# A change to a kernel

A Trainium2 kernel in raw Bass. Each change is traced through the code before it is run; then its result is given, and at the end why.

## The inputs

The reference program's inputs, by name, type and shape:

~~~text
x: float32 [4, 512, 512]
fside_BxS2xS2_0: float32 [4, 512, 512]
ctx_1024: float32 [4, 512, 256]
L0_attn_q_weight: float32 [512, 512]
L0_attn_k_weight: float32 [512, 512]
L0_attn_v_weight: float32 [512, 512]
L0_attn_o_weight: float32 [512, 512]
L0_attn_q_bias: float32 [512]
L0_attn_k_bias: float32 [512]
L0_attn_v_bias: float32 [512]
L0_attn_o_bias: float32 [512]
L0_ffn_router_w: float32 [8, 512]
L0_ffn_w1: float32 [2048, 512]
L0_ffn_b1: float32 [2048]
L0_ffn_w2: float32 [512, 2048]
L0_ffn_b2: float32 [512]
~~~

## The kernel

This version passes the check below. Parts that the changes do not touch are left out, as marked.

~~~python
from contextlib import ExitStack
import concourse.bass as bass
from concourse import mybir
F32, BF16, F16, U32 = mybir.dt.float32, mybir.dt.bfloat16, mybir.dt.float16, mybir.dt.uint32
ALU, ACT, AX = mybir.AluOpType, mybir.ActivationFunctionType, mybir.AxisListType
RMAX = bass.bass_isa.ReduceOp.max
P = 128
B, S, D = 4, 512, 512
T = B * S
NT = T // P
CT = D // P
HEADS, DH = 32, 16
CHUNK = 64
NC = T // CHUNK
GH = 4
NG = HEADS // GH
NI = B * NG
# ... lines 18 to 24 stand in the diff
HALVES = ((0, 0), (0, 1), (1, 0))
E, CAP, FF = 8, 128, 2048
SLOTS = E * CAP
ST = SLOTS // P
FT = FF // P
FFH = D // 2
# ... lines 31 to 39 stand in the diff
    def __call__(self, ins):
        self.n += 1
        ins.then_inc(self.sem, 1)
        self.eng.wait_ge(self.sem, self.n)
def decoder_kernel(nc, x, fside, ctxw, wq, wk, wv, wo, wt, brows, router, w1, b1, w2, b2, out):
    ctx = ExitStack()
    with ctx:
        def sb(name, shape, dt=F32):
            return ctx.enter_context(nc.sbuf_tensor(name, shape, dt))
        def sem(name):
            return ctx.enter_context(nc.semaphore(name))
        def dram(name, shape, dt=F32):
            return nc.dram_tensor(name, shape, dt, kind="Internal").ap()
        slab = [sb(f"slab{i}", [P, 8192]) for i in range(5)]
        X = slab[0][:, :].rearrange("p (t d) -> p t d", d=D)
# ... lines 55 to 62 stand in the diff
        WTMP = slab[4][:, 6144:8192].rearrange("p (o d) -> p o d", o=CT)
        V = slab[4][:, :].rearrange("p (b g k c) -> p b g k c", b=B, g=NG, k=KB)
        DGI = slab[2][:, 5120:7168].rearrange("p (m d) -> p m d", d=D)
        DGS = slab[2][:, 4096:5120].rearrange("p (m d) -> p m d", d=D)
        SWI = slab[3][:, 6144:7680].rearrange("p (m d) -> p m d", d=D)
# ... lines 68 to 75 stand in the diff
        DIN = (D, FFH)
        def tiles(n, lo, width, dt=F32):
            a = slab[n][:, lo:lo + (width * 4 if dt == F32 else width * 2)]
# ... lines 79 to 118 left out
        HB = sb("HB", [P, 4, D])
        SWV, SWO = sb("SWV", [P, D]), sb("SWO", [P, D])
        identf, ones = sb("identf", [P, P]), sb("ones", [P, P])
        identb = sb("identb", [P, P], BF16)
# ... lines 123 to 127 left out
        ve, rstd, half = sb("ve", [P, NT]), sb("rstd", [P, NT]), sb("half", [P, NT])
        sw, swi, wamax = sb("sw", [P, 4, CT]), sb("swi", [P, 4, CT]), sb("wamax", [P, CT])
        brow = sb("brow", [4, D])
# ... lines 131 to 133 left out
        small = {n: sb(n, [P, CT * NC]) for n in ("mx", "mn", "cbias", "cmax", "ind", "pw", "inv", "pws", "sc")}
        tm, tmaxb, s0, s0i = sb("tm", [P, NC]), sb("tmaxb", [P, NC]), sb("s0", [P, NC]), sb("s0i", [P, NC])
        s0col = sb("s0col", [P, NT])
# ... lines 137 to 146 stand in the diff
        lsc = [small["sc"][:, 2 * CT * c:2 * CT * (c + 1)].rearrange("p (a i) -> p a i", a=2) for c in range(2)]
        lin = [small["inv"][:, 2 * CT * c:2 * CT * (c + 1)].rearrange("p (a i) -> p a i", a=2) for c in range(2)]
# ... lines 149 to 190 left out
        WBANK = (0, 1, 6, 7)
        b2row = WOT[:, 0]
# ... lines 193 to 199 stand in the diff
        CBT = small["mn"][:, :].rearrange("p (c n) -> p c n", c=CT)
        DEN = dram("denominators", [NI * GH, S])
        BCN = B * CT * (S // CHUNK)
        def bc(ap):
            return ap.unsqueeze(2).broadcast_to([P, ap.shape[1], CHUNK])
        def by_chain(ap):
            return ap.rearrange("p (a b t) -> p a b t", a=2, b=2)
        def by_chunk(ap):
# ... lines 208 to 214 stand in the diff
        x_in = [sem(f"x_in{b}") for b in range(B)]
        w_in = [sem(f"w_in{m}") for m in range(4)]
        b_in, wt_in, dgi_ready, hot_ready, swi_ready, swi_out = (
            sem(n) for n in ("b_in", "wt_in", "dgi_ready", "hot_ready", "swi_ready", "swi_out"))
        hot_mm, dgo_ready = sem("hot_mm"), sem("dgo_ready")
        dve_own, pool_own = sem("dve_own"), sem("pool_own")
        consts = sem("consts")
        sw_ready, w_scaled, wi_ready, wb_tr, wb_out = (
            sem(n) for n in ("sw_ready", "w_scaled", "wi_ready", "wb_tr", "wb_out"))
        ve_ready, rstd_ready, rows_ready, rows_tr, rows_out = (
            sem(n) for n in ("ve_ready", "rstd_ready", "rows_ready", "rows_tr", "rows_out"))
        tm_ready, tmax_ready, qs_ready, q_dve, q_act, q_step = (
# ... lines 227 to 237 stand in the diff
        mrow_in = [sem("mrow_in0"), sem("mrow_in1")]
        st_ready, probs, vst_ready, pv_done, cx_copied = (
            sem(n) for n in ("st_ready", "probs", "vst_ready", "pv_done", "cx_copied"))
        cx_out = [sem("cx_out0"), sem("cx_out1")]
        den_in = [sem("den_in0"), sem("den_in1")]
        rd_ready, rb_mm = sem("rd_ready"), sem("rb_mm")
        norm_done = sem("norm_done")
        o_mm, o_scaled, x1_done = (sem(n) for n in ("o_mm", "o_scaled", "x1_done"))
        lw_in = [sem(f"lw_in{n}") for n in range(4)]
# ... lines 247 to 258 left out
        sq_ready, b1_ready, f_mm, f_sum, f_top, f_scales, wt_lo, x_lo, gelu_done, hid_lo = (
            sem(n) for n in ("sq_ready", "b1_ready", "f_mm", "f_sum", "f_top", "f_scales", "wt_lo", "x_lo", "gelu_done", "hid_lo"))
        f1_mm, gelu_out, f2_mm, y_ready, y_out = (sem(n) for n in ("f1_mm", "gelu_out", "f2_mm", "y_ready", "y_out"))
        def steps(eng, body):
            for i in range(RING):
                body(i, i)
            with eng.Fori(1, NI // RING - 1) as n:
                for r in range(RING):
                    body(n * RING + r, r)
            for i in range(NI - RING, NI):
# ... lines 269 to 297 stand in the diff
        block = ctx.enter_context(nc.Block())
        @block.sync
        def _(sp):
# ... lines 301 to 303 left out
            def load_x(b):
                sp.dma_start(X[:, 4 * b:4 * b + 4], x[b].rearrange("(t p) d -> p t d", p=P)).then_inc(x_in[b], 16)
# ... lines 306 to 311 left out
            sp.dma_start(brow[:, :], brows).then_inc(b_in, 16)
            for m in (2, 3):
                sp.wait_ge(wi_ready, m - 1)
                load_w(m)
# ... lines 316 to 352 stand in the diff
                for h in range(GH):
                    p0 = 64 * (r % 2) + DH * h
                    dst = CTX[p0:p0 + DH, g] if isinstance(i, int) else slab[1][p0:p0 + DH, bass.ds((i - r % 2) * (S // 2), S)]
                    sp.dma_start(dst, CXS[32 * h:32 * h + DH, r % 2]).then_inc(cx_out[r % 2], 16)
# ... lines 357 to 363 stand in the diff
                if not (isinstance(i, int) and i == 0):
                    send_context(i - 1, (r - 1) % RING)
# ... lines 366 to 370 left out
            for c in cx_out:
                sp.wait_ge(c, 5 * 16 * (NI // 2))
            sp.dma_start(DENS[ROWS_A:P], DEN[ROWS_A:P]).then_inc(den_in[1], 16)
            sp.wait_ge(pv_done, KB * NI)
            for n in range(LSTEPS):
                if n >= 4:
                    sp.wait_ge(l_wq, n - 3)
                src = (fside, ctxw)[layer(n)][batch(n)]
# ... lines 379 to 395 left out
        def _(pool):
# ... lines 397 to 420 left out
            def quantise(k):
                pool.wait_ge(tm_ready, k)
                nc.gpsimd.partition_all_reduce(tmaxb[:, :], tm[:, :], P, RMAX).then_inc(tmax_ready, 1)
            pool.wait_ge(consts, 3)
# ... lines 425 to 439 stand in the diff
                wait(pool, pv_done, KB * (i - 1))
                src = slab[4][:, bass.ds(i * (KB * 64), KB * 64)].rearrange("p (k h j) -> p k h j", k=KB, h=GH)
# ... lines 442 to 444 left out
                if isinstance(i, int) and i in (EARLY, EARLY + 1):
                    n = 64 * (i - EARLY)
                    nc.gpsimd.tensor_copy(SPREAD.rearrange("p (r j) -> p r j", j=DH)[:, n:n + 64],
                                          identf[:, n:n + 64].unsqueeze(2).broadcast_to([P, 64, DH])).then_inc(consts, 1)
# ... lines 449 to 505 left out
        def _(dve):
# ... lines 507 to 525 left out
            def norm(k):
# ... lines 527 to 529 left out
                for t in range(NT):
                    if t >= 4:
                        dve.wait_ge(rows_tr, NT * (k - 1) + t - 3)
                    nc.vector.tensor_scalar(HB[:, t % 4], X[:, t], mv[:, t, 0:1], rstd[:, t:t + 1],
                                            ALU.subtract, ALU.mult).then_inc(rows_ready, 1)
            def extremes(b):
                lo, hi = b * BCN // B, (b + 1) * BCN // B
# ... lines 537 to 543 stand in the diff
                own(nc.vector.tensor_scalar(flat["cbias"], flat["sc"], 0.5, None, ALU.mult))
                own(nc.vector.tensor_tensor(flat["mx"], flat["mx"], flat["cbias"], ALU.subtract))
                own(nc.vector.tensor_tensor(flat["mn"], flat["cbias"], flat["mn"], ALU.subtract))
                own(nc.vector.tensor_tensor(flat["cmax"], flat["mx"], flat["mn"], ALU.max))
                nc.vector.tensor_reduce(tm[:, :].rearrange("p (b n) -> p b n", b=B),
# ... lines 549 to 554 stand in the diff
                def four(ap):
# ... lines 556 to 578 left out
                for n, m in enumerate(((0, 1, 2), (3,))[k - 1]):
                    ins = nc.vector.tensor_scalar(pick[n].rearrange("p (b g n) -> p b g n", b=B, g=4),
                                                  s0i[0:4, :].rearrange("p (b n) -> p b n", b=B).unsqueeze(2).broadcast_to(
                                                      [4, B, 4, NC // B]), identf[0:4, m:m + 1], None, ALU.mult)
                ins.then_inc(cbt_ready, 1)
# ... lines 584 to 609 stand in the diff
            dve.wait_ge(hot_mm, 2)
            nc.vector.tensor_copy(hot[:, :], PS[:, 7, :]).then_inc(hot_ready, 1)
            nc.vector.tensor_copy(below[:, :], PS[:, 6, 0:2]).then_inc(hot_ready, 1)
            for b in range(B):
                dve.wait_ge(x_in[b], 16)
# ... lines 615 to 676 stand in the diff
            for n in range(B * CT):
                if n == 0:
                    dve.wait_ge(den_in[0], 16)
                    nc.vector.reciprocal(RECIP[0:ROWS_A], DENS[0:ROWS_A]).then_inc(rd_ready, 1)
                if n == 2 * CT:
                    dve.wait_ge(den_in[1], 16)
                    nc.vector.reciprocal(RECIP[ROWS_A:P], DENS[ROWS_A:P]).then_inc(rd_ready, 1)
                dve.wait_ge(rb_mm, n + 1)
                nc.vector.tensor_tensor(CTX[:, n], CTX[:, n], PS[:, NORM_BANKS[n]], ALU.mult).then_inc(norm_done, 1)
# ... lines 686 to 694 stand in the diff
            for t in range(NT):
# ... lines 696 to 919 left out
        def _(pe):
# ... lines 921 to 963 left out
            def chunk_bias(k, first, banks):
# ... lines 965 to 971 left out
                ins.then_inc(cb_ready, 1)
            pe.wait_ge(swi_out, 1)
            pe.wait_ge(wt_in, 64)
# ... lines 975 to 986 stand in the diff
                    b = 2 * half + q
# ... lines 988 to 990 left out
                    if u == q == 0:
                        pe.wait_ge(cbp_ready, 1)
                    ins = nc.tensor.matmul(PS[:, qk_banks(u) + q, :], CBP[32 * b:32 * b + PARTS, m, P * o:P * o + P],
                                           hot[32 * b:32 * b + PARTS, :], start=False, stop=True)
                ins.then_inc(qk_mm, 1)
                if u >= 2:
                    pe.wait_ge(v_scaled, u - 1)
                for i in range(CT):
# ... lines 999 to 1031 stand in the diff
                for h in range(GH):
                    ins = nc.tensor.matmul(PS[32 * h:32 * h + 32, 6, :], VST[:, r % 2, k, h, :], PROB[:, k, h, :],
                                           start=k == 0, stop=k == KB - 1)
# ... lines 1035 to 1058 stand in the diff
            def spread(lo, hi):
                for n in range(lo, hi):
                    early = n < ROWS_A * DH // P
# ... lines 1062 to 1079 stand in the diff
            spread(sum(SPREADS.values()), B * CT)
            pe.wait_ge(norm_done, B * CT)
            pe.wait_ge(dgo_ready, 1)
# ... lines 1083 to 1091 stand in the diff
                    nc.tensor.matmul(PS[:, t % 4, :], QT[:, t // 4, i, P * (t % 4):P * (t % 4) + P], WB[:, 3, i], start=i == 0,
# ... lines 1093 to 1099 stand in the diff
            def turn_maxima(n):
# ... lines 1101 to 1114 left out
            def turn(n, k):
                c = chain(n)
                ps = PS[:, 4 * c + 2 * (1 - k):4 * c + 2 * (1 - k) + 2].rearrange("p a b -> p (a b)").bitcast(BF16)
# ... lines 1118 to 1208 left out
        def _(act):
# ... lines 1210 to 1230 left out
            def quantise(k):
                lo, hi = Q_DVE, Q_DVE + Q_ACT
                a, _ = quantised(lo, hi)
                act.wait_ge(qs_ready, k)
                for bias, scale in ((small["ind"], None), (None, small["inv"])):
                    for q in range(lo, hi):
                        part, _ = quantised(q, q + 1)
                        nc.scalar.activation(part, part, ACT.Identity, bias=bias[:, q:q + 1] if bias else rnd[:, 0:1],
                                             scale=scale[:, q:q + 1] if scale else 1.0).then_inc(q_step, 1)
                    count_q[0] += hi - lo
                    act.wait_ge(q_step, count_q[0])
                nc.scalar.activation(a, a, ACT.Identity, bias=rnd[:, 1:2]).then_inc(q_step, 1)
                count_q[0] += 1
                act.wait_ge(q_step, count_q[0])
                for q in range(lo, hi):
                    part, _ = quantised(q, q + 1)
                    ins = nc.scalar.activation(QTF[:, CHUNK * q:CHUNK * q + CHUNK], part, ACT.Copy,
                                               scale=small["pws"][:, q:q + 1])
                ins.then_inc(q_act, 1)
# ... lines 1250 to 1260 left out
            act.wait_ge(swi_ready, 3)
            nc.scalar.activation(SWI, PS[:, 0:3], ACT.Copy).then_inc(swi_out, 1)
            for n, row in enumerate((SWV, SWO)):
# ... lines 1264 to 1293 stand in the diff
            act.wait_ge(swi_ready, 4)
            nc.scalar.activation(SWIO, PS[:, 6, :], ACT.Copy).then_inc(swi_out, 1)
# ... lines 1296 to 1300 left out
            for n in range(LSTEPS):
                c, a = chain(n), layer(n)
                act.wait_ge(l_scale, n + 1)
                for t in range(4):
                    nc.scalar.activation(LW[c][a][:, t], LW[c][a][:, t], ACT.Identity, bias=rnd[:, 0:1],
                                         scale=lin[c][:, 1, t:t + 1]).then_inc(l_scaled, 1)
# ... lines 1307 to 1312 left out
                for k, dst in enumerate((LXT, LWT)):
                    ps = PS[:, 4 * c + 2 * (1 - k):4 * c + 2 * (1 - k) + 2].rearrange("p a b -> p (a b)").bitcast(BF16)
# ... lines 1315 to 1340 left out
            for n in range(2 * FT):
# ... lines 1342 to 1345 left out
                nc.scalar.activation(HB[:, n % 4], PS[:, n % 4], ACT.Gelu, bias=b1col[:, j:j + 1],
                                     scale=fback1).then_inc(gelu_done, 1)
# ... lines 1348 to 1351 left out
def kernel(**inputs):
# ... lines 1353 to 1357 left out
    arrays, args = {}, []
# ... lines 1359 to 1365 stand in the diff
    laid["weights_turned"] = _np.stack([_np.asarray(laid[f"L0_attn_{name}_weight"]).T for name in "qkvo"])
# ... lines 1367 to 1375 left out
~~~

## The check

Each version is built for the chip and then run in the instruction-level simulator with its race detector on. The run must end, and the outputs must be finite and agree with the reference within bounds. A version can fail by a data race, a semaphore race, a deadlock, NaN or inf, wrong values, a read of memory that it has not written, or a refusal by the build. The simulator fills memory that was never written with NaN and refuses most reads of bytes that still belong to an earlier tile.

## Change 1, to the kernel above

~~~diff
--- before.py
+++ after.py
@@ -18,7 +18,6 @@
 KB = S // P
 QMAX = 7.0
 ROUND = 12582912.0
-TWO_ONES = 1.0 + 0x3F80 / 2.0 ** 23
 LN_EPS = 1e-5
 W_TOP, H_TOP = 2.0 ** 14, 2.0 ** 15
 X_NORM = 23.0
@@ -31,9 +30,13 @@
 EPS = 1e-6
 Q8 = 127.0
 RING = 4
-MROW = 96
-Q_PARTS = (0, 0, 0, 1, 1, 2)
-K_PARTS = (0, 1, 2, 0, 1, 0)
+MROW = 48
+Q_PARTS = (0, 0, 1)
+K_PARTS = (0, 1, 0)
+LOW = 64
+ROW_UNIT = 2.0 ** 12
+QK_TOP = 2.0 ** 12
+QK_BOUND = 1400.0 * QMAX
 class Own:
     def __init__(self, eng, sem):
         self.eng, self.sem, self.n = eng, sem, 0
@@ -55,8 +58,8 @@
         HT = slab[1][:, :].rearrange("p (b c t) -> p b c t", b=B, c=CT)
         QT = slab[2][:, 0:4096].bitcast(BF16).rearrange("p (b c t) -> p b c t", b=B, c=CT)
         QTF = slab[2][:, 0:4096].bitcast(BF16)
-        XF = [slab[2][:, 4096:6144], slab[2][:, 6144:8192], slab[1][:, 6144:8192]]
-        SPLIT = slab[1][:, 0:6144].bitcast(BF16).rearrange("p (r s t) -> p r s t", r=2, s=3)
+        XF = [slab[3][:, 1024 * n:1024 * n + 1024] for n in range(1, 4)]
+        SPLIT = slab[3][:, 4096:7168].bitcast(F16).rearrange("p (r s t) -> p r s t", r=3, s=2)
         WT3 = slab[3][:, 0:6144].rearrange("p (m i o) -> p m i o", m=3, i=CT)
         WR = slab[4][:, 0:4096].rearrange("p (r o d) -> p r o d", r=2, o=CT)
         WI = slab[4][:, 4096:6144].bitcast(BF16).rearrange("p (r o d) -> p r o d", r=2, o=CT)
@@ -68,8 +71,9 @@
         CBP = slab[3][:, 0:768].bitcast(BF16).rearrange("p (m d) -> p m d", d=D)
         DGO, SWIO = slab[4][:, 4352:4864], slab[4][:, 4864:5376]
         CBPO = slab[4][:, 4096:4352].bitcast(BF16)
-        QP = slab[2][:, 0:4096].bitcast(BF16).rearrange("p (r h q) -> p r h q", r=RING, h=GH)
-        KP = slab[2][:, 4096:8192].bitcast(BF16).rearrange("p (r h q) -> p r h q", r=RING, h=GH)
+        QP = slab[2][:, 4096:6144].bitcast(F16).rearrange("p (r h q) -> p r h q", r=RING, h=2)
+        KP = slab[2][:, 6144:8192].bitcast(F16).rearrange("p (r h q) -> p r h q", r=RING, h=2)
+        identh = slab[2][:, 0:64].bitcast(F16)
         PROB = slab[3][:, :].rearrange("p (k h q) -> p k h q", k=KB, h=GH)
         CTX = slab[1][:, :].rearrange("p (g q) -> p g q", q=S)
         H2 = slab[1][:, :].rearrange("p (t d) -> p t d", d=D)
@@ -137,10 +141,12 @@
         AQ = sb("AQ", [P, 2, CT, NC])
         CBY = HB[:, 0:3]
         NM = SWV[:, 144:144 + 16 * RING].rearrange("p (r n) -> p r n", r=RING)
-        MS = SWV[:, 128:144].bitcast(BF16)
-        MT = SWV[0:32, 0:128].bitcast(BF16).rearrange("p (a q) -> p a q", a=2)
+        MS = SWV[:, 128:144].bitcast(F16)
+        MS_PARTS = MS.rearrange("p (a c n) -> p c a n", a=2, c=2)
+        MT = SWV[0:32, 0:128].bitcast(F16).rearrange("p (a q) -> p a q", a=2)
         rnd = sb("rnd", [P, 4])
         below = rnd[:, 2:4]
+        bound, bounds, qk_scale = sb("bound", [P, 4]), sb("bounds", [P, 4]), sb("qk_scale", [P, 4])
         lr, ls, lsi = sb("lr", [P, CT]), sb("ls", [P, CT]), sb("lsi", [P, CT])
         roots = small["mx"][:, 2 * CT:4 * CT].rearrange("p (a i) -> p a i", a=2)
         lmax = small["mx"][:, 0:2 * CT].rearrange("p (a i) -> p a i", a=2)
@@ -193,7 +199,7 @@
         YR = WOT[:, 1:3]
         PS = ctx.enter_context(nc.psum_tensor("PS", [P, 8, 512], F32))
         WTRB = PS[:, 4:6, :].rearrange("p a b -> p (a b)").bitcast(BF16).rearrange("p (i o) -> p i o", i=CT)
-        QKS = [dram(f"{n}_split", [3, NI, GH * DH, S], BF16) for n in "qk"]
+        QKS = [dram(f"{n}_split", [3, NI, 2 * DH, 2, S], F16) for n in "qk"]
         METAD = dram("slot_tokens", [SLOTS, 4])
         pick = [small[n][0:4, :] for n in ("mx", "cmax", "pw")]
         CBX = [t.rearrange("p (c r) -> p c r", c=CT) for t in (slab[3][:, 7680:8192], slab[4][:, 5376:5888])]
@@ -208,7 +214,7 @@
             return ap.rearrange("p (n k) -> p n k", k=CHUNK)
         def over_channels(ap):
             return ap[:, :].rearrange("p (b c n) -> p c b n", b=B, c=CT)
-        Q_DVE, Q_ACT = 100, 28
+        Q_HALF, Q_DVE, Q_ACT = 64, 100, 28
         def quantised(lo, hi):
             a = slab[1][:, CHUNK * lo:CHUNK * hi]
             return a, by_chunk(a)
@@ -227,11 +233,11 @@
             sem(n) for n in ("tm_ready", "tmax_ready", "qs_ready", "q_dve", "q_act", "q_step"))
         cbt_ready, dg_ready, swrow_ready, cb_ready, cbp_ready, ab_ready = (
             sem(n) for n in ("cbt_ready", "dg_ready", "swrow_ready", "cb_ready", "cbp_ready", "ab_ready"))
-        qk_mm, qk_scaled, qk_h, qk_r, qk_m, qk_l = (
-            sem(n) for n in ("qk_mm", "qk_scaled", "qk_h", "qk_r", "qk_m", "qk_l"))
-        split_out = [sem("split_out0"), sem("split_out1")]
+        qk_mm, qk_scaled, qk_h, qk_l = (sem(n) for n in ("qk_mm", "qk_scaled", "qk_h", "qk_l"))
+        bound_ready, bounds_ready, scale_ready, kp_ready, identh_ready = (
+            sem(n) for n in ("bound_ready", "bounds_ready", "scale_ready", "kp_ready", "identh_ready"))
+        split_out = [sem(f"split_out{r}") for r in range(3)]
         v_mm, v_scaled = sem("v_mm"), sem("v_scaled")
-        at_ready = sem("at_ready")
         qk_in = [sem(f"qk_in{r}") for r in range(RING)]
         s_ready, s_free, ms_ready, mt_ready, mt_copied = (
             sem(n) for n in ("s_ready", "s_free", "ms_ready", "mt_ready", "mt_copied"))
@@ -269,29 +275,27 @@
                 body(i, i % RING)
         ORDER = [(0, 0), (1, 0), (0, 1), (1, 1), (2, 0), (2, 1), (3, 0), (3, 1)]
         DONE = {k: ORDER.index((k, 1)) for k in range(KB)}
-        FIRST, TURNED = 12, 8
-        TURN = [("S", 1 + (n + FIRST) // 16, (n + FIRST) % 16) for n in range(16)]
-        TURN.insert(TURNED, ("M", 1, 0))
-        LEAD = [(2 * s + (2 * s >= TURNED), 2 * s + 2 + (2 * s + 2 >= TURNED)) for s in range(8)]
-        SBANK = (0, 1, 7)
-        def previous(n):
-            n -= {0: 2, 1: 2, 2: 5}.get(n, 3)
-            return n % len(TURN), n // len(TURN)
-        NORM_BANKS = 3 * SBANK + (2, 3, 4, 5) + SBANK
+        FIRST = 7
+        TURN_STEP, TURN = 2, 6
+        SBANKS = (0, 2)
+        STBANK = (4, 5, 7)
+        def st_turn(t):
+            return t if t < TURN else t + 1
+        def st_bank(t):
+            return STBANK[st_turn(t) % 3]
+        NORM_BANKS = (0, 1, 2, 3, 0, 1, 2, 3) + STBANK + (0, 1, 2, 3, STBANK[0])
         SPREADS = {1: 1, 2: 1, 3: 1, 5: 1, 6: 1, 7: 1}
         def norm_banks(k):
             return 4 if k < 3 else 2
         def qk_banks(u):
             return 2 * (u % 3)
-        def xf(k):
-            return XF[(k + 1) % 3]
         def exists(j):
             return not isinstance(j, int) or 0 <= j < NI
-        def turns(i, lo=0, hi=len(TURN)):
+        def pairs(i, lo=0, hi=8):
             for n in range(lo, hi):
-                kind, ahead, m = TURN[n]
+                ahead, x = 1 + (n + FIRST) // 8, (n + FIRST) % 8
                 if exists(i + ahead):
-                    yield kind, i + ahead, m, n
+                    yield i + ahead, ahead, x, n
         def wait(eng, semaphore, value):
             if not isinstance(value, int) or value > 0:
                 eng.wait_ge(semaphore, value)
@@ -316,37 +320,36 @@
             for m in range(4):
                 sp.dma_start(WT3[:, m] if m < 3 else WOT[:, :, :], wt[m].rearrange("(i p) o -> p i o", p=P)).then_inc(wt_in, 16)
             def load_qk(i, r):
-                row = 0
-                for count in (3, 2, 1):
+                for a in range(2):
                     for m, dst in enumerate((QP, KP)):
-                        part = Q_PARTS[row // DH]
-                        src = QKS[m][part:part + 1] if m == 0 else QKS[m][0:count]
-                        src = src[:, bass.ds(i, 1)].rearrange("s a (j h) q -> j (s a) (h q)", h=GH)
-                        if m == 0:
-                            src = src.broadcast_to([DH, count, GH * S])
-                        sp.dma_start(dst[row:row + DH * count, r].rearrange("p h q -> p (h q)"),
+                        src = QKS[m][:, bass.ds(i, 1), DH * a:DH * a + DH].rearrange("s i j h q -> j (s i) (h q)")
+                        sp.dma_start(dst[LOW * a:LOW * a + MROW, r].rearrange("p h q -> p (h q)"),
                                      src).then_inc(qk_in[r], 16)
-                    row += DH * count
-            for k in range(8):
-                m, o = k % 2, k // 2
-                sp.wait_ge(qk_l, k + 1)
-                for s in range(3):
-                    sp.dma_start(QKS[m][s].rearrange("(b g) r q -> (g r) b q", b=B)[P * o:P * o + P],
-                                 SPLIT[:, k % 2, s].rearrange("p (b q) -> p b q", b=B)).then_inc(split_out[k % 2], 16)
-                if k == 5:
+            def store_split(u):
+                sp.wait_ge(qk_l, u + 1)
+                half, m, o = u // 8, u % 2, u % 8 // 2
+                for slot, part in enumerate((Q_PARTS, K_PARTS)[m]):
+                    sp.dma_start(QKS[m][slot].rearrange("(b g) x h q -> (g x h) b q", b=B)[P * o:P * o + P, 2 * half:2 * half + 2],
+                                 SPLIT[:, u % 3, part].rearrange("p (b q) -> p b q", b=2)).then_inc(split_out[u % 3], 16)
+            for u in range(NT):
+                store_split(u)
+                if u == 4:
+                    sp.wait_ge(kp_ready, 1)
                     sp.wait_ge(split_out[0], 48)
                     sp.wait_ge(split_out[1], 48)
-                    sp.wait_ge(v_mm, NT)
-                    sp.wait_ge(qk_mm, 16)
                     load_qk(0, 0)
                     load_qk(1, 1)
-            for half_out in split_out:
-                sp.wait_ge(half_out, 48 * 4)
-            load_qk(2, 2)
+                if u == 7:
+                    sp.wait_ge(split_out[2], 48)
+                    sp.wait_ge(split_out[0], 48 * 2)
+                    load_qk(2, 2)
+            for r in range(3):
+                sp.wait_ge(split_out[r], 48 * len(range(r, NT, 3)))
             def send_maxima(j, r):
                 wait(sp, mt_copied, j + 1)
-                sp.dma_start(QP[MROW:MROW + 2, r % RING].rearrange("a h (t q) -> a (h t) q", t=4),
-                             MT[:, r % 2]).then_inc(mrow_in[r % 2], 16)
+                for a in range(2):
+                    sp.dma_start(QP[LOW * a + MROW:LOW * a + MROW + 2, r % RING].rearrange("c h (t q) -> c (h t) q", t=4),
+                                 MT[16 * a:16 * a + 16, r % 2]).then_inc(mrow_in[r % 2], 16)
             def send_context(i, r):
                 sp.wait_ge(cx_copied, i + 1)
                 g = (i - r % 2) // 2 if isinstance(i, int) else (i - r % 2) * S
@@ -357,7 +360,7 @@
                 sp.dma_start(DEN[bass.ds(i * GH, GH)], CXS[DH:P:32, r % 2]).then_inc(cx_out[r % 2], 16)
             def body(i, r):
                 if exists(i + 3):
-                    wait(sp, st_ready, 8 * i)
+                    wait(sp, st_ready, 16 * i)
                     load_qk(i + 3, (r + 3) % RING)
                 if exists(i + 1):
                     send_maxima(i + 1, r + 1)
@@ -425,15 +428,14 @@
             weight_diagonals(0)
             weight_diagonals(1)
             inv_std(0, 2, 1)
+            pool.wait_ge(bound_ready, 1)
+            nc.gpsimd.partition_all_reduce(bounds[:, :], bound[:, :], P, RMAX).then_inc(bounds_ready, 1)
             weight_diagonals(2)
             weight_diagonals(3)
             quantise(1)
-            def third(k):
-                pool.wait_ge(qk_m, k + 1)
-                nc.gpsimd.tensor_tensor(SPLIT[:, k % 2, 2], xf(k), SPLIT[:, k % 2, 1],
-                                        ALU.subtract).then_inc(qk_l, 1)
-            for k in range(8):
-                third(k)
+            pool.wait_ge(swi_ready, 3)
+            pool.wait_ge(swrow_ready, 2)
+            nc.gpsimd.memset(KP[:, :, :, :], ROW_UNIT).then_inc(kp_ready, 1)
             pool.wait_ge(v_scaled, NT)
             own(nc.gpsimd.memset(VST[:, :, :, :, DH:32], 1.0))
             def body(i, r):
@@ -537,7 +539,31 @@
                 _, v = quantised(lo, hi)
                 nc.vector.tensor_reduce(small["mx"][:, lo:hi], v, AX.X, ALU.max)
                 own(nc.vector.tensor_reduce(small["mn"][:, lo:hi], v, AX.X, ALU.min))
-            def quantise(k):
+            def bound_of_scores():
+                dve.wait_ge(b_in, 16)
+                own(nc.vector.memset(bound[:, :], 0.0))
+                own(nc.vector.tensor_reduce(bound[:, 0:2], sw[:, 0:2], AX.X, ALU.max))
+                own(nc.vector.tensor_reduce(qk_scale[0:4, 0:1], brow[:, :], AX.X, ALU.max, apply_absolute_value=True))
+                nc.vector.tensor_scalar(bound[0:4, 2:4], identf[0:4, 0:2], qk_scale[0:4, 0:1], None,
+                                        ALU.mult).then_inc(bound_ready, 1)
+            def scales_of_scores():
+                dve.wait_ge(bounds_ready, 1)
+                own(nc.vector.scalar_tensor_tensor(bounds[:, 0:2], bounds[:, 0:2], QK_BOUND, bounds[:, 2:4], ALU.mult, ALU.add))
+                nc.vector.scalar_tensor_tensor(qk_scale[:, 2:3], bounds[:, 0:1], QK_TOP ** -2.0, bounds[:, 1:2], ALU.mult,
+                                               ALU.mult).then_inc(scale_ready, 1)
+                own(nc.vector.reciprocal(bounds[:, 2:4], bounds[:, 0:2]))
+                own(nc.vector.tensor_scalar(qk_scale[:, 0:2], bounds[:, 2:4], QK_TOP, None, ALU.mult))
+            def chunk_bias_parts(k, ps, scale, part, first=0):
+                y = CBY[:, first:first + part.shape[1]]
+                dve.wait_ge(cb_ready, k)
+                own(nc.vector.tensor_tensor(y, ps, scale, ALU.mult))
+                for g in range(2):
+                    own(nc.vector.tensor_copy(part, y))
+                    ins = nc.vector.scalar_tensor_tensor(part if g else y, part, below[:, g:g + 1], y, ALU.mult, ALU.add)
+                    if g == 0:
+                        own(ins)
+                ins.then_inc(cbp_ready, 1)
+            def quantise(k, bias_parts):
                 s = small
                 flat = {n: s[n][:, :] for n in s}
                 own(nc.vector.tensor_tensor(flat["sc"], flat["mx"], flat["mn"], ALU.add))
@@ -549,6 +575,8 @@
                                         s["cmax"][:, :].rearrange("p (b c n) -> p b n c", b=B, c=CT), AX.X,
                                         ALU.max).then_inc(tm_ready, 1)
                 own(nc.vector.memset(flat["pw"], 2.0 ** -7))
+                if k == 1:
+                    scales_of_scores()
                 dve.wait_ge(tmax_ready, k)
                 def each_tile(ap):
                     return ap[:, :].rearrange("p (b n) -> p b n", b=B).unsqueeze(2).broadcast_to([P, B, CT, NC // B])
@@ -584,26 +612,19 @@
                 own(nc.vector.tensor_scalar(flat["ind"], flat["cbias"], -1.0, None, ALU.mult))
                 nc.vector.tensor_tensor(four(s["pws"]), four(s["sc"]), each_tile(s0i), ALU.mult).then_inc(qs_ready, 1)
                 dve.wait_ge(qs_ready, k)
-                part, v = quantised(0, Q_DVE)
-                own(nc.vector.tensor_tensor(v, v, bc(s["cbias"][:, 0:Q_DVE]), ALU.subtract))
-                own(nc.vector.tensor_tensor(v, v, bc(s["inv"][:, 0:Q_DVE]), ALU.mult))
-                own(nc.vector.tensor_scalar(part, part, ROUND, ROUND, ALU.add, ALU.subtract))
-                nc.vector.tensor_tensor(by_chunk(QTF[:, 0:CHUNK * Q_DVE]), v, bc(s["pws"][:, 0:Q_DVE]),
-                                        ALU.mult).then_inc(q_dve, 1)
+                for lo, hi in ((0, Q_HALF), (Q_HALF, Q_DVE)):
+                    part, v = quantised(lo, hi)
+                    own(nc.vector.tensor_tensor(v, v, bc(s["cbias"][:, lo:hi]), ALU.subtract))
+                    own(nc.vector.tensor_tensor(v, v, bc(s["inv"][:, lo:hi]), ALU.mult))
+                    own(nc.vector.tensor_scalar(part, part, ROUND, ROUND, ALU.add, ALU.subtract))
+                    nc.vector.tensor_tensor(by_chunk(QTF[:, CHUNK * lo:CHUNK * hi]), v, bc(s["pws"][:, lo:hi]),
+                                            ALU.mult).then_inc(q_dve, 1)
+                    if lo == 0:
+                        bias_parts()
                 for u in range(2):
-                    nc.vector.tensor_copy(s0col[64 * u:64 * u + 64, :],
-                                          s0[64 * u:64 * u + 64, :].rearrange("p (t u) -> p u t", u=2)[:, u]).then_inc(q_dve, 1)
-                dve.wait_ge(q_dve, 3 * k)
-            def chunk_bias_parts(k, ps, scale, part):
-                y = CBY[:, 0:part.shape[1]]
-                dve.wait_ge(cb_ready, k)
-                own(nc.vector.tensor_tensor(y, ps, scale, ALU.mult))
-                for g in range(2):
-                    own(nc.vector.tensor_copy(part, y))
-                    ins = nc.vector.scalar_tensor_tensor(part if g else y, part, below[:, g:g + 1], y, ALU.mult, ALU.add)
-                    if g == 0:
-                        own(ins)
-                ins.then_inc(cbp_ready, 1)
+                    ins = nc.vector.tensor_copy(s0col[64 * u:64 * u + 64, :],
+                                                s0[64 * u:64 * u + 64, :].rearrange("p (t u) -> p u t", u=2)[:, u])
+                    own(ins)
             own(nc.vector.tensor_copy(COMB.rearrange("p (t j) -> p t j", j=8), identb[0:8, 0:8].unsqueeze(1).broadcast_to([8, 16, 8])))
             own(nc.vector.tensor_copy(GROUP.rearrange("p (b g j) -> p b g j", b=4, g=4),
                                       identf[0:4, 0:4].unsqueeze(1).unsqueeze(3).broadcast_to([4, 4, 4, 8])))
@@ -615,62 +636,67 @@
                 statistics(KB * b, KB * b + KB)
                 if b < 2:
                     weight(b)
+            bound_of_scores()
             norm(1)
             weight(2)
             weight(3)
             for b in range(B):
                 dve.wait_ge(rows_out, KB * (b + 1))
                 extremes(b)
-            quantise(1)
+            def bias_parts():
+                dve.wait_ge(swi_out, 3)
+                chunk_bias_parts(1, PS[:, 5:7], SWI[:, 0:2], CBP[:, 0:2])
+                chunk_bias_parts(1, PS[:, 7:8], SWI[:, 2:3], CBP[:, 2:3], 2)
+            quantise(1, bias_parts)
             for m in range(2):
                 ins = nc.vector.tensor_tensor(AQ[:, m], s0[:, :].unsqueeze(1).broadcast_to([P, CT, NC]),
                                               sw[:, m].unsqueeze(2).broadcast_to([P, CT, NC]), ALU.mult)
             own(ins)
-            nc.vector.tensor_scalar(AQ[:, 0], AQ[:, 0], DH ** -0.5, None, ALU.mult).then_inc(ab_ready, 1)
-            dve.wait_ge(ab_ready, 1)
-            dve.wait_ge(swi_out, 3)
-            chunk_bias_parts(1, PS[:, 5:8], SWI, CBP)
-            def rest(k):
-                dve.wait_ge(qk_h, k + 1)
-                nc.vector.tensor_tensor(xf(k), xf(k), SPLIT[:, k % 2, 0], ALU.subtract).then_inc(qk_r, 1)
+            nc.vector.tensor_scalar(AQ[:, 0], AQ[:, 0], qk_scale[:, 0:1], DH ** -0.5, ALU.mult, ALU.mult).then_inc(ab_ready, 1)
+            nc.vector.tensor_scalar(AQ[:, 1], AQ[:, 1], qk_scale[:, 1:2], None, ALU.mult).then_inc(ab_ready, 1)
+            dve.wait_ge(ab_ready, 2)
+            def rest(u):
+                dve.wait_ge(qk_h, u + 1)
+                nc.vector.tensor_tensor(SPLIT[:, u % 3, 1], XF[u % 3], SPLIT[:, u % 3, 0], ALU.subtract).then_inc(qk_l, 1)
             for u in range(NT):
-                k, half = u // 2, u % 2
-                m, o = k % 2, k // 2
+                half, m, o = u // 8, u % 2, u % 8 // 2
                 dve.wait_ge(qk_mm, u + 1)
-                if k >= 3:
-                    dve.wait_ge(qk_l, k - 2)
+                if u >= 3:
+                    dve.wait_ge(qk_l, u - 2)
                 ps = PS[:, qk_banks(u):qk_banks(u) + 2].rearrange("p a (n k) -> p (a n) k", k=CHUNK)
-                nc.vector.tensor_tensor(by_chunk(xf(k)[:, 1024 * half:1024 * half + 1024]), ps,
-                                        bc(AQ[:, m, o, 16 * half:16 * half + 16]), ALU.mult).then_inc(qk_scaled, 1)
+                nc.vector.tensor_tensor(by_chunk(XF[u % 3]), ps, bc(AQ[:, m, o, 16 * half:16 * half + 16]),
+                                        ALU.mult).then_inc(qk_scaled, 1)
                 dve.wait_ge(v_mm, u + 1)
                 nc.vector.scalar_tensor_tensor(V[:, u // KB, :, u % KB], PS[:, 6 + u % 2].rearrange("p (g c) -> p g c", g=NG),
                                                s0col[:, u:u + 1], SWV[:, :].rearrange("p (g c) -> p g c", g=NG),
                                                ALU.mult, ALU.mult).then_inc(v_scaled, 1)
-                if half and k:
-                    rest(k - 1)
-            rest(7)
-            for r in range(2):
-                dve.wait_ge(qk_l, 6 + r)
-                nc.vector.memset(XF[r][MROW:MROW + 2], TWO_ONES).then_inc(at_ready, 1)
-            dve.wait_ge(qk_r, 8)
-            def maxima(i, r, lo=0):
-                for kind, j, m, n in turns(i, lo):
-                    ring = (r + TURN[n][1]) % RING
-                    if kind == "M":
-                        dve.wait_ge(mt_ready, j + 1)
-                        wait(dve, mrow_in[ring % 2], 8 * (j - ring % 2))
-                        nc.vector.tensor_copy(MT[:, ring % 2], PS[0:32, SBANK[n % 3], 0:64].bitcast(BF16)
-                                              ).then_inc(mt_copied, 1)
-                        continue
-                    dve.wait_ge(s_ready, 16 * j + m + 1)
-                    nc.vector.tensor_reduce(NM[:, ring, m:m + 1], PS[:, SBANK[n % 3], :], AX.X, ALU.max,
-                                            negate=True).then_inc(s_free, 1)
-                    if m == 15:
-                        dve.wait_ge(s_free, 16 * j + 16)
+                if u:
+                    rest(u - 1)
+            rest(NT - 1)
+            dve.wait_ge(v_scaled, NT)
+            nc.vector.tensor_copy(identh, identf[:, :]).then_inc(identh_ready, 1)
+            def maxima(i, r):
+                for j, ahead, x, n in pairs(i):
+                    ring, bank = (r + ahead) % RING, SBANKS[x % 2]
+                    dve.wait_ge(s_ready, 8 * j + x + 1)
+                    nc.vector.tensor_reduce(NM[:, ring].rearrange("p (a x) -> p a x", a=2)[:, :, x], PS[:, bank:bank + 2, :], AX.X,
+                                            ALU.max, negate=True).then_inc(s_free, 1)
+                    if x == 7:
+                        dve.wait_ge(s_free, 8 * j + 8)
+                        nm = NM[:, ring].rearrange("p (a x) -> p a x", a=2)
                         wait(dve, mt_ready, j)
-                        nc.vector.tensor_copy(MS[:, 0:16], NM[:, ring]).then_inc(ms_ready, 1)
+                        nc.vector.tensor_scalar(MS_PARTS[:, 0], nm, 1.0 / ROW_UNIT, None, ALU.mult).then_inc(ms_ready, 1)
                         dve.wait_ge(ms_ready, 2 * j + 1)
-                        nc.vector.tensor_tensor(MS[:, 16:32], NM[:, ring], MS[:, 0:16], ALU.subtract).then_inc(ms_ready, 1)
+                        nc.vector.scalar_tensor_tensor(MS_PARTS[:, 1], nm, 1.0 / ROW_UNIT, MS_PARTS[:, 0], ALU.mult,
+                                                       ALU.subtract).then_inc(ms_ready, 1)
+                    if n == TURN_STEP and exists(i + 1):
+                        turned_maxima(i + 1, (r + 1) % RING)
+                if isinstance(i, int) and i == NI - 2:
+                    turned_maxima(i + 1, (r + 1) % RING)
+            def turned_maxima(j, ring):
+                dve.wait_ge(mt_ready, j + 1)
+                wait(dve, mrow_in[ring % 2], 16 * (j - ring % 2))
+                nc.vector.tensor_copy(MT[:, ring % 2], PS[0:32, STBANK[TURN % 3], 0:64].bitcast(F16)).then_inc(mt_copied, 1)
             maxima(-2, -2)
             maxima(-1, -1)
             steps(dve, maxima)
@@ -686,9 +712,10 @@
                 if n % CT == CT - 1:
                     dve.wait_ge(norm_done, n + 1)
                     extremes(n // CT)
-            quantise(2)
-            dve.wait_ge(swi_out, 4)
-            chunk_bias_parts(2, PS[:, 7:8], SWIO.unsqueeze(1), CBPO.unsqueeze(1))
+            def bias_parts():
+                dve.wait_ge(swi_out, 4)
+                chunk_bias_parts(2, PS[:, 7:8], SWIO.unsqueeze(1), CBPO.unsqueeze(1))
+            quantise(2, bias_parts)
             def residual(t):
                 dve.wait_ge(o_scaled, t + 1)
                 nc.vector.tensor_tensor(X[:, t], X[:, t], HB[:, t % 4], ALU.add).then_inc(x1_done, 1)
@@ -975,12 +1002,13 @@
             pe.wait_ge(b_in, 16)
             pe.wait_ge(swi_out, 3)
             chunk_bias(1, 0, (5, 6, 7))
-            pe.wait_ge(q_dve, 3)
-            pe.wait_ge(q_act, 1)
             pe.wait_ge(hot_ready, 2)
+            pe.wait_ge(q_dve, 1)
             for u in range(NT):
-                k, half = u // 2, u % 2
-                m, o = k % 2, k // 2
+                half, m, o = u // 8, u % 2, u % 8 // 2
+                if u == 8:
+                    pe.wait_ge(q_dve, 2)
+                    pe.wait_ge(q_act, 1)
                 if u >= 3:
                     pe.wait_ge(qk_scaled, u - 2)
                 for q in range(2):
@@ -999,33 +1027,40 @@
                     nc.tensor.matmul(PS[:, 6 + u % 2, :], QT[:, u // 4, i, P * (u % 4):P * (u % 4) + P], WB[:, 2, i],
                                      start=i == 0, stop=False)
                 r0, c0 = 32 * (u // KB), P * (u % KB)
+                if u == 0:
+                    pe.wait_ge(cbp_ready, 2)
                 nc.tensor.matmul(PS[:, 6 + u % 2, :], hot[r0:r0 + PARTS, c0:c0 + P], CBP[r0:r0 + PARTS, 2], start=False,
                                  stop=True).then_inc(v_mm, 1)
             pe.wait_ge(qk_scaled, NT)
             pe.wait_ge(v_scaled, NT)
-            pe.wait_ge(at_ready, 1)
-            def ahead(i, r, lo, hi):
-                for kind, j, m, n in turns(i, lo, hi):
-                    was, item = previous(n)
-                    while isinstance(i, int) and i + item + TURN[was][1] >= NI:
-                        was, back = previous(was)
-                        item += back
-                    if TURN[was][0] == "S":
-                        wait(pe, s_free, 16 * (i + item + TURN[was][1]) + TURN[was][2] + 1)
-                    else:
-                        wait(pe, mt_copied, i + item + TURN[was][1] + 1)
-                    if kind == "M":
-                        pe.wait_ge(ms_ready, 2 * j + 2)
-                        nc.tensor.transpose(PS[0:32, SBANK[n % 3], 0:64].bitcast(BF16), MS, identb[:, :]).then_inc(mt_ready, 1)
-                        continue
-                    ring = (r + TURN[n][1]) % RING
-                    if m == 0:
-                        pe.wait_ge(qk_in[ring], j * (96 // RING) + (96 - 96 // RING * ring))
-                    h, t = m // 4, m % 4
-                    nc.tensor.matmul(PS[:, SBANK[n % 3], :], QP[0:MROW, ring, h, P * t:P * t + P], KP[0:MROW, ring, h, :],
-                                     start=True, stop=True).then_inc(s_ready, 1)
+            def scores(i, r, lo, hi):
+                for j, ahead, x, n in pairs(i, lo, hi):
+                    ring, bank = (r + ahead) % RING, SBANKS[x % 2]
+                    if x == 0:
+                        pe.wait_ge(qk_in[ring], j * (64 // RING) + (64 - 64 // RING * ring))
+                    wait(pe, s_free, 8 * j + x - 1)
+                    p, t = x // 4, x % 4
+                    for a in range(2):
+                        rows = slice(LOW * a, LOW * a + MROW)
+                        ins = nc.tensor.matmul(PS[:, bank + a, :], QP[rows, ring, p, P * t:P * t + P], KP[rows, ring, p, :],
+                                               start=True, stop=True)
+                    ins.then_inc(s_ready, 1)
+            def turn_maxima_of(j, i):
+                pe.wait_ge(ms_ready, 2 * j + 2)
+                wait(pe, probs, 16 * i + TURN - 2)
+                nc.tensor.transpose(PS[0:32, STBANK[TURN % 3], 0:64].bitcast(F16), MS, identh).then_inc(mt_ready, 1)
+            def st_bank_free(i, t):
+                n = st_turn(t) - 3
+                if n < 0:
+                    wait(pe, probs, 16 * (i - 1) + (14, 15, 13)[n + 3] + 1)
+                elif n != TURN:
+                    pe.wait_ge(probs, 16 * i + (n if n < TURN else n - 1) + 1)
+                elif exists(i + 1):
+                    pe.wait_ge(mt_copied, i + 2)
+                else:
+                    pe.wait_ge(probs, 16 * i + n - 2)
             def context(i, r, k):
-                pe.wait_ge(probs, 8 * i + DONE[k] + 1)
+                pe.wait_ge(probs, 16 * i + 2 * DONE[k] + 2)
                 if k == 0:
                     pe.wait_ge(vst_ready, i + 1)
                     wait(pe, cx_copied, i)
@@ -1035,24 +1070,23 @@
                 ins.then_inc(pv_done, 1)
             def body(i, r):
                 if isinstance(i, int) and i == NI - 1:
-                    pe.wait_ge(s_free, 16 * NI)
-                    pe.wait_ge(mt_copied, NI)
-                for s, (k, pair) in enumerate(ORDER):
+                    pe.wait_ge(s_free, 8 * NI)
+                for s, (k, p) in enumerate(ORDER):
                     if s == 0:
-                        pe.wait_ge(mrow_in[r % 2], 8 * (i - r % 2) + 16)
-                    wait(pe, probs, 8 * i + s - 1)
-                    for h in range(2):
-                        ins = nc.tensor.matmul(PS[:, 2 + 2 * (s % 2) + h, :],
-                                               KP[0:MROW + 2, r, 2 * pair + h, P * k:P * k + P],
-                                               QP[0:MROW + 2, r, 2 * pair + h, :], start=True, stop=True)
-                    ins.then_inc(st_ready, 1)
-                    lo, hi = LEAD[s]
-                    ahead(i, r, lo, lo + 1)
+                        pe.wait_ge(mrow_in[r % 2], 16 * (i - r % 2) + 32)
+                    for a in range(2):
+                        st_bank_free(i, 2 * s + a)
+                    for a in range(2):
+                        rows = slice(LOW * a, LOW * a + MROW + 2)
+                        nc.tensor.matmul(PS[:, st_bank(2 * s + a), :], KP[rows, r, p, P * k:P * k + P], QP[rows, r, p, :],
+                                         start=True, stop=True).then_inc(st_ready, 1)
+                    scores(i, r, s, s + 1)
                     if s in (0, 2) and not (isinstance(i, int) and i == 0):
                         context(i - 1, (r - 1) % RING, 2 + s // 2)
                     if s in (4, 6):
                         context(i, r, (s - 4) // 2)
-                    ahead(i, r, lo + 1, hi)
+                    if s == TURN_STEP and exists(i + 1):
+                        turn_maxima_of(i + 1, i)
                     if isinstance(i, int) and i == NI - 1 and s in SPREADS:
                         n = sum(SPREADS[q] for q in SPREADS if q < s)
                         spread(n, n + SPREADS[s])
@@ -1062,18 +1096,18 @@
                     if n == 0 or n == ROWS_A * DH // P:
                         pe.wait_ge(consts, 6)
                         pe.wait_ge(rd_ready, 1 if early else 2)
-                    if n == 9:
-                        pe.wait_ge(probs, 8 * NI)
-                    if 3 <= n < 9:
-                        pe.wait_ge(norm_done, n - 2)
-                    if n >= 13:
-                        pe.wait_ge(norm_done, n - 6)
+                    if n == 8:
+                        pe.wait_ge(probs, 16 * NI)
+                    if NORM_BANKS[n] in NORM_BANKS[:n]:
+                        pe.wait_ge(norm_done, max(q for q in range(n) if NORM_BANKS[q] == NORM_BANKS[n]) + 1)
                     rows = ROWS_A if early else P
                     nc.tensor.matmul(PS[:, NORM_BANKS[n]], SPREAD[0:rows, P * n:P * n + P], RECIP[0:rows],
                                      start=True, stop=True).then_inc(rb_mm, 1)
-            ahead(-2, -2, 0, len(TURN))
-            ahead(-1, -1, 0, len(TURN))
-            pe.wait_ge(at_ready, 2)
+            scores(-2, -2, 0, 8)
+            scores(-1, -1, 0, TURN_STEP + 1)
+            pe.wait_ge(identh_ready, 1)
+            turn_maxima_of(0, -1)
+            scores(-1, -1, TURN_STEP + 1, 8)
             steps(pe, body)
             context(NI - 1, RING - 1, 2)
             context(NI - 1, RING - 1, 3)
@@ -1083,9 +1117,11 @@
             pe.wait_ge(cx_copied, NI)
             nc.tensor.matmul(PS[:, 6, :], ones[:, :], DGO, start=True, stop=True).then_inc(swi_ready, 1)
             chunk_bias(2, 3, (7,))
-            pe.wait_ge(q_dve, 6)
-            pe.wait_ge(q_act, 2)
+            pe.wait_ge(q_dve, 3)
             for t in range(NT):
+                if t == 8:
+                    pe.wait_ge(q_dve, 4)
+                    pe.wait_ge(q_act, 2)
                 if t >= 4:
                     pe.wait_ge(o_scaled, t - 3)
                 for i in range(CT):
@@ -1093,7 +1129,7 @@
                                      stop=False)
                 r0, c0 = 32 * (t // KB), P * (t % KB)
                 if t == 0:
-                    pe.wait_ge(cbp_ready, 2)
+                    pe.wait_ge(cbp_ready, 3)
                 nc.tensor.matmul(PS[:, t % 4, :], hot[r0:r0 + PARTS, c0:c0 + P], CBPO[r0:r0 + PARTS, :], start=False,
                                  stop=True).then_inc(o_mm, 1)
             pe.wait_ge(o_scaled, NT)
@@ -1264,30 +1300,30 @@
                 act.wait_ge(swrow_ready, n + 1)
                 nc.scalar.activation(row[:, :], PS[:, 4 + n], ACT.Copy).then_inc(swi_out, 1)
             quantise(1)
-            def second(k):
-                act.wait_ge(qk_r, k + 1)
-                nc.scalar.activation(SPLIT[:, k % 2, 1], xf(k), ACT.Copy).then_inc(qk_m, 1)
-            act.wait_ge(q_dve, 3)
-            for k in range(8):
-                act.wait_ge(qk_scaled, 2 * k + 2)
-                if k >= 2:
-                    act.wait_ge(split_out[k % 2], 48 * (k // 2))
-                nc.scalar.activation(SPLIT[:, k % 2, 0], xf(k), ACT.Copy).then_inc(qk_h, 1)
-                if k:
-                    second(k - 1)
-            second(7)
+            for u in range(NT):
+                act.wait_ge(qk_scaled, u + 1)
+                if u >= 3:
+                    act.wait_ge(split_out[u % 3], 48 * (u // 3))
+                nc.scalar.activation(SPLIT[:, u % 3, 0], XF[u % 3], ACT.Copy).then_inc(qk_h, 1)
+            act.wait_ge(scale_ready, 1)
+            score_scale = act.alloc_register("score_scale")
+            act.load(score_scale, qk_scale[0:1, 2:3].bitcast(mybir.dt.int32))
+            act.wait_ge(qk_l, NT)
+            for r in range(3):
+                act.wait_ge(split_out[r], 48 * len(range(r, NT, 3)))
             def copy_context(i, r):
                 act.wait_ge(pv_done, KB * i + KB)
                 wait(act, cx_out[r % 2], 40 * (i - r % 2))
                 nc.scalar.activation(CXS[:, r % 2], PS[:, 6, :], ACT.Copy).then_inc(cx_copied, 1)
             def body(i, r):
-                for s, (k, pair) in enumerate(ORDER):
-                    act.wait_ge(st_ready, 8 * i + s + 1)
-                    if pair == 0:
+                for t in range(16):
+                    (k, p), a = ORDER[t // 2], t % 2
+                    act.wait_ge(st_ready, 16 * i + t + 1)
+                    if p == a == 0:
                         wait(act, pv_done, KB * (i - 1) + k + 1)
-                    nc.scalar.activation(PROB[:, k, 2 * pair:2 * pair + 2], PS[:, 2 + 2 * (s % 2):4 + 2 * (s % 2), :],
-                                         ACT.Exp).then_inc(probs, 1)
-                    if s == 2 and not (isinstance(i, int) and i == 0):
+                    nc.scalar.activation(PROB[:, k, 2 * a + p], PS[:, st_bank(t), :], ACT.Exp,
+                                         scale=score_scale).then_inc(probs, 1)
+                    if t == 5 and not (isinstance(i, int) and i == 0):
                         copy_context(i - 1, (r - 1) % RING)
             steps(act, body)
             copy_context(NI - 1, RING - 1)
@@ -1359,7 +1395,7 @@
     laid = dict(inputs)
     def by_position(a):
         a = _np.asarray(a)
-        return a.reshape((CT, 2, GH, DH) + a.shape[1:]).swapaxes(2, 3).reshape(a.shape)
+        return a.reshape((CT, 2, 2, 2, DH) + a.shape[1:]).swapaxes(3, 4).reshape(a.shape)
     for name in "qk":
         laid[f"L0_attn_{name}_weight"] = by_position(inputs[f"L0_attn_{name}_weight"])
         laid[f"L0_attn_{name}_bias"] = by_position(inputs[f"L0_attn_{name}_bias"])
~~~

### Trace

1. Hunks in the diff's order.
   - Constants: `MROW` 48, `LOW` 64, three-slot `Q_PARTS`/`K_PARTS`, `ROW_UNIT`, `QK_TOP`, `QK_BOUND`.
   - Views: `XF` and `SPLIT` move to slab[3]; `QP`/`KP` become F16 in slab[2] 4096:8192; `identh` takes slab[2] 0:64.
   - `MS`/`MT` become F16; `bound`, `bounds`, `qk_scale` are new; `QKS` changes shape; semaphores are replaced.
   - Schedule helpers: `SBANKS` (0,2), `STBANK` (4,5,7), `pairs`, `NORM_BANKS`.
   - SP: `load_qk`, `store_split`, `send_maxima`. Pool: bound all-reduce, `KP` memset.
   - DVE: score bounds, `quantise` in two parts with `bias_parts` inside, `rest`, `maxima`, `turned_maxima`.
   - PE: `q_dve` counts, `scores`, turn, `st_bank_free`, `spread`. ACT: split copies, register scale, per-bank Exp. Host: head permutation.

2. slab[3] sharing. `XF` covers 1024:4096, `SPLIT` 4096:7168, `SWI` 6144:7680, `CBP` 0:768. Does the third split slot destroy `SWI` early? ACT writes `SPLIT[:, 2, 0]` after `act.wait_ge(qk_scaled, 3)`, which DVE issues after both `chunk_bias_parts` calls read `SWI`. `WT3` ends with PE work before `cb_ready`. `PROB` later covers the slab; ACT first waits `qk_l` 16 and 6, 5, 5 stores on the three `split_out`. That closes it.

3. slab[2]. `KP` 6144:8192 overlaps `DGI`; the memset follows `swi_ready` 3 and `swrow_ready` 2, and `load_qk(0, 0)` follows `kp_ready`. `identh` lies on `QT`; DVE has waited `v_mm` up to 16 and `v_scaled` 16, and V matmul 15 is PE's last read of `QT` in that phase, with matmuls completing in order as the Trainium skill's TensorE page states.

4. Split pipeline. For u = 0, 1, 2, 3, 15 the ring slots are 0, 1, 2, 0, 0. At u = 3 DVE waits `qk_l` 1 before rewriting `XF[0]`, and ACT waits `split_out[0]` 48 before rewriting `SPLIT`. Can SP's `split_out[0]` ≥ 48 after u = 4 be met by mixed increments from u = 0 and u = 3? Store 3 needs `qk_l` 4, hence ACT's earlier wait for 48, so store 0 is whole before store 3 starts. At u = 7, `split_out[0]` ≥ 96 is covered the same way by ACT's wait at u = 6. Items 0 and 1 need o = 0 (u = 0, 1); item 2 needs u = 2, 3. All are stored.

5. Layout. `(b g) x h q -> (g x h) b q` gives 8·32·2 = 512 rows, 128 per o. The host order (o, g, a, d, p) matches x = 16a+d, h = p, so the head is 2a+p, as in `PROB[:, k, 2 * a + p]`. The load places 16·3 = 48 rows at 0 and 64. Products are hh, hl, lh. Rows 48 and 49 of `KP` keep 4096 from the memset.

6. Early start of the projections. After `q_dve` 1, chunks 0:64 are columns 0:4096, which is b = 0, 1; u < 8 reads only those. At u = 8, `q_dve` 2 and `q_act` 1 cover the rest. V at u = 0 writes bank 6 before `cbp_ready` 2: is bank 6 still being read? `cbp_ready` 1, already waited at `u == q == 0`, follows the read of `PS[:, 5:7]`. Bank 7 is written at u = 1, after `cbp_ready` 2. qk at u = 2 writes banks 4 and 5, also free.

7. `bias_parts` inside `quantise`: does DVE wait on a PE that waits on DVE? `cbt_ready` is raised before `qs_ready`, and PE's printed `q_dve` wait comes after `chunk_bias`. For the second pass PE needs `cbt_ready` 2, `norm_done` 16, `dgo_ready` 1 and earlier work, and `q_dve` 3 is 2+1. No printed cycle. The `s0col` copies no longer raise `q_dve`; DVE's own V read follows `own(ins)`. The reader that raises `o_scaled` sits in left-out lines, so that is not settled by print.

8. Bounds. `sw[:, 0:2]` exists after weights 0 and 1; `bound_ready`, `bounds_ready` and `scale_ready` order DVE, Pool, DVE, ACT. `qk_scale[0:4, 0:1]` is rewritten only after that round trip. Size: |q| ≤ 4096·0.25 and |k| ≤ 4096 give a row maximum of at most 16·1024·4096, and divided by 4096 this is 16384, below F16's limit.

9. Scores. In `pairs`, n = 0 gives ahead 1, x = 7; n = 1..7 gives ahead 2, x = 0..6. `maxima(-2)` does item 0, x = 0..6; `maxima(-1)` does x = 7, then item 1, and turns item 0 at n = 2. PE's prologue does the same. The wait `s_free` ≥ 8j+x-1 frees the bank pair used two pairs before. At i = 30 only n = 0 exists, so the extra `turned_maxima(31)` covers it; PE turns at s = 2. The two row groups write different banks, so row tiles do not meet in one bank.

10. ST banks. Seventeen turns per item: turn 0, 1, 2 reuse turns 15, 16, 14, which are t = 14, 15, 13, exactly the tuple. Turn 9 (t = 8) waits `mt_copied` i+2. The transpose waits `probs` 16i+4, the reader of turn 3. For i = 0, bank 4 is held by item 0's transpose, but `mrow_in` ≥ 32 follows its copy.

11. Deadlock at s = 2: ACT after t = 5 waits `pv_done` 4i, from `context(i-1, 3)` at s = 2. PE reaches it needing `probs` 16i+3; ACT has passed that. The t = 8 wait needs DVE's copy, which needs only `mt_ready` i+2 and an old `mrow_in`. Counts agree: `mrow_in` 32 per item, `qk_in` 64 per load; item 5 waits 80+64-16 = 128, two loads.

12. Maxima data. The transpose gives row 16a+8c+x; the DMA sends 16 rows to [2, 8, 128], c outer. NM, MS and MT lie in `SWV`, whose last printed reader is V; DVE waits `v_scaled` 16 first. F16 input and F16 PSUM output agree, and 128 is even.

13. Norm. Banks 0–3 are free after `s_free` 256; n = 8 waits `probs` 512; n = 15 reuses bank 4 and waits `norm_done` 9.

14. Operands. `scale=score_scale` is a register filled by `act.load` after `scale_ready`. The Trainium skill's ScalarE page names immediates and pointer operands for scale; whether the builder takes a register as the immediate is not shown. This is the main unsettled point. Pointer-plus-immediate `tensor_scalar` is legal.

15. No fault follows from the printed lines. The riskiest new access is the `STBANK` rotation with the transpose in it, closed by `wait(pe, probs, 16 * (i - 1) + (14, 15, 13)[n + 3] + 1)` and `pe.wait_ge(mt_copied, i + 2)`. The forecast is a pass, with a build refusal over the register scale as the residual risk.

Verdict before the run: it passes the check (chance of passing: 73 in 100).

### Result

The version passed the check. It also gave the right result on a Trainium2 chip.

## Why change 1 passed

A near version failed with a data race:

~~~text
RaceCondition: Single-core race (core 0)
WRITE(HB) without proper synchronization with prior op READ(HB) which is DVE instruction #126, but this WRITE is only synchronized with DVE instructions through #125.
Prior Instruction I-1140 : DVE TensorScalarPtr wait:S[dve_own]>=56 out=[dt.bfloat16@slab3_set:[[16384, 128], [1, 1024]]] in=[dt.bfloat16@slab3_set:[[16384, 128], [1, 1024]], dt.float32@rnd_set+3:[[4, 128], [1, 1]], dt.float32@HB_set:[[2048, 128], [1, 1024]]] op0=AluOpType.mult reverse0=False op1=AluOpType.add reverse1=False apply_transpose=False is_tensor_scalar_addr=False is_scalar_tensor_tensor=True is_tensor_tensor_scan=False negate_second_output=False  update:S[cbp_ready]++1
[cut]
~~~

From that version to this one:

~~~diff
--- before.py
+++ after.py
@@ -554,6 +554,6 @@
                 own(nc.vector.reciprocal(bounds[:, 2:4], bounds[:, 0:2]))
                 own(nc.vector.tensor_scalar(qk_scale[:, 0:2], bounds[:, 2:4], QK_TOP, None, ALU.mult))
-            def chunk_bias_parts(k, ps, scale, part):
-                y = CBY[:, 0:part.shape[1]]
+            def chunk_bias_parts(k, ps, scale, part, first=0):
+                y = CBY[:, first:first + part.shape[1]]
                 dve.wait_ge(cb_ready, k)
                 own(nc.vector.tensor_tensor(y, ps, scale, ALU.mult))
@@ -647,5 +647,5 @@
                 dve.wait_ge(swi_out, 3)
                 chunk_bias_parts(1, PS[:, 5:7], SWI[:, 0:2], CBP[:, 0:2])
-                chunk_bias_parts(1, PS[:, 7:8], SWI[:, 2:3], CBP[:, 2:3])
+                chunk_bias_parts(1, PS[:, 7:8], SWI[:, 2:3], CBP[:, 2:3], 2)
             quantise(1, bias_parts)
             for m in range(2):
~~~

The easiest place to break is the pair of `chunk_bias_parts` calls in `bias_parts`. Within a call, the `tensor_tensor` into `y`, both `tensor_copy` instructions and the g = 0 `scalar_tensor_tensor` go through `own`, which waits. The last one, g = 1, only gets `ins.then_inc(cbp_ready, 1)`; DVE does not wait for it. It still reads `y`. The second call's `dve.wait_ge(cb_ready, k)` asks for the same value 1 again, so it adds no order.

In the near version both calls took `y` from the start of `CBY`. The second call's first instruction therefore overwrote row 0 of `HB` while the first call's last read had nothing ordering it. The message names that pair: DVE #126, a bf16 write to slab3 reading 1024 `HB` elements (two rows of 512), updating `cbp_ready`, against an `HB` write synchronized only through #125.

Here `y = CBY[:, first:first + part.shape[1]]` with `first` = 2 gives rows 0–1 to the first call and row 2 to the second. The outputs `CBP[:, 0:2]` and `CBP[:, 2:3]` are disjoint as well, so no wait is needed. The rule that same-queue issue alone does not order a DVE read and a later DVE overwrite comes from the message; the VectorE page shows stale same-engine reads after writes, and does not state this overwrite case.

The trace in hindsight. The pass rests mainly on steps 2, 4, 6, 9, 10 and 11, whose counts hold on recount: 6, 5 and 5 stores, 17 turns with tuple (14, 15, 13), 128 for item 5. The place the near version broke was not examined: steps 2 and 6 follow `SWI`, `CBP` and the banks of the two calls, but not `y` in `HB`. Step 15's choice of riskiest access therefore missed it. Step 2's `WT3` remark and step 7's `o_scaled` doubt rest on left-out lines. The result settles step 14: the build takes the register `score_scale`. It also shows that step 7's removed `q_dve` increments left no race that the check found.

To carry over. When one DVE helper call is split into two back-to-back calls sharing scratch, check whether the first call's last instruction is waited on, and if not, that the second call's scratch rows are disjoint from the rows it reads.
